# A change to a kernel

A Trainium2 kernel in raw Bass. Each change is traced through the code before it is run; then its result is given, and at the end why.

## The inputs

From the reference program:

~~~python
kernel_name = 'mk_sandwich_d1_jaxref_r4_e9ebc0'
_drawn_inputs = setup_inputs
def setup_inputs(seed: int=0):
    np.random.seed(seed)
    _w = jnp.asarray
    def _L0_attn_setup():
        import jax, jax.numpy as jnp
        import numpy as np
        B, S, HIDDEN = (2, 512, 1024)
        TP = 2
        PART = HIDDEN // TP
        NUM_HEADS = 16 // TP
        HEAD_DIM = PART // NUM_HEADS
        MASKED_BIAS = -10000.0
        key = jax.random.key(seed)
        k_x, k_wq, k_bq, k_wo, k_bo = jax.random.split(key, 5)
        x = jax.random.normal(k_x, (B, S, HIDDEN), dtype=jnp.float32)
        w_qkv = jax.random.normal(k_wq, (3 * PART, HIDDEN), dtype=jnp.float32) * 0.02
        b_qkv = jax.random.normal(k_bq, (3 * PART,), dtype=jnp.float32) * 0.02
        w_o = jax.random.normal(k_wo, (HIDDEN, PART), dtype=jnp.float32) * 0.02
        b_o = jax.random.normal(k_bo, (HIDDEN,), dtype=jnp.float32) * 0.02
        return {'x': x, 'w_qkv': w_qkv, 'b_qkv': b_qkv, 'w_o': w_o, 'b_o': b_o}
    _L0_attn_in = _L0_attn_setup()
    def _L0_ffn_setup():
        import jax, jax.numpy as jnp
        import numpy as np
        RANKS = (8, 16, 32, 64)
        TOPK = 1
        SCALING = 1.0 / 4
        key = jax.random.key(seed)
        ks = jax.random.split(key, 7)
        D_IN, D_OUT, MAX_R, N_RANKS = (1024, 1024, 64, len(RANKS))
        B_, S_ = (4, 512)
        return {'hidden_states': jax.random.normal(ks[0], (B_, S_, D_IN), jnp.float32), 'W': jax.random.normal(ks[1], (D_OUT, D_IN), jnp.float32) * 0.02, 'b': jax.random.normal(ks[2], (D_OUT,), jnp.float32) * 0.02, 'A': jax.random.normal(ks[3], (MAX_R, D_IN), jnp.float32) * 0.02, 'B': jnp.zeros((D_OUT, MAX_R), jnp.float32) + jax.random.normal(ks[4], (D_OUT, MAX_R), jnp.float32) * 0.02, 'gate_w': jax.random.normal(ks[5], (N_RANKS, D_IN), jnp.float32) * 0.02, 'gate_b': jax.random.normal(ks[6], (N_RANKS,), jnp.float32) * 0.02}
    _L0_ffn_in = _L0_ffn_setup()
    _d = {'L0_attn_x': _L0_attn_in['x'], 'L0_attn_w_qkv': _L0_attn_in['w_qkv'], 'L0_attn_b_qkv': _L0_attn_in['b_qkv'], 'L0_attn_w_o': _L0_attn_in['w_o'], 'L0_attn_b_o': _L0_attn_in['b_o'], 'L0_ffn_W': _L0_ffn_in['W'], 'L0_ffn_b': _L0_ffn_in['b'], 'L0_ffn_A': _L0_ffn_in['A'], 'L0_ffn_B': _L0_ffn_in['B'], 'L0_ffn_gate_w': _L0_ffn_in['gate_w'], 'L0_ffn_gate_b': _L0_ffn_in['gate_b']}
    _x0 = _d['L0_attn_x']
    _d['L0_attn_x'] = jax.random.normal(jax.random.fold_in(jax.random.key(seed), 1), (8, 512, 1024), dtype=_x0.dtype)
    del _x0
    return _d
def setup_inputs(seed=0):
    import zlib
    import numpy as np
    out = dict(_drawn_inputs(seed))
    spreads = {}
    factors = {'L0_ffn_b': 3.238, 'L0_ffn_gate_b': 22.242}
    for name, (base, spread) in spreads.items():
        noise = np.random.default_rng([zlib.crc32(name.encode()), seed]).standard_normal(out[name].shape)
        drawn = base * np.exp(spread * noise) if base else spread * noise
        out[name] = jnp.asarray(drawn.astype(out[name].dtype))
    for name, factor in factors.items():
        out[name] = (out[name] * factor).astype(out[name].dtype)
    return out
~~~

## The kernel

This version passes the check below. Parts that the changes do not touch are left out, as marked.

~~~python
from contextlib import ExitStack
import concourse.bass as bass
from concourse import mybir
ALU = mybir.AluOpType
ACT = mybir.ActivationFunctionType
AX = mybir.AxisListType
F32 = mybir.dt.float32
F32R = mybir.dt.float32r
U32 = mybir.dt.uint32
P = 128
EPS = 1e-5
MASKED = -10000.0
class OutputWeights:
    def __init__(self, nc, ctx, NB, S, D, PART, R, NAG):
        def sb(name, shape, dt, c=ctx):
            return c.enter_context(nc.sbuf_tensor(name, shape, dt))
        KD, KV = D // P, PART // P
# ... lines 18 to 36 left out
        self.mv = sb("mv2", [P, 3, 2], F32)
        self.var_eps = sb("var_eps2", [P, 3], F32)
        self.rstd = sb("rstd2", [P, 3], F32)
        self.shift = sb("shift", [P, 3], F32)
        self.xs = sb("xt", [P, 2, D], F32)
        self.floats = 2 * (D // P * NAG + PART // P * D + D) + 3 * 2 * PART + 5 * D
# ... lines 43 to 45 left out
        self.chunks += [("wag", k, wag_raw[:, k, :], self.wagh[:, k, :], self.wagl[:, k, :]) for k in range(KD)]
def vals_tile(valsT, b, i):
# ... lines 48 to 54 stand in the diff
    HD = 64
    NH = PART // HD
    NPAIR = NH // 2
    KD = D // P
    NT = S // P
    assert NT == 4 and NH == 8 and S == 512
    PT_OFF = [0, 512, 896, 1152]
    PT_N = 1280
    PT_GROUP = [(0, 512), (512, 512), (1024, 256)]
# ... lines 64 to 88 stand in the diff
        def sem(name):
            return ctx.enter_context(nc.semaphore(name))
        wh = sb("wh", [P, KD, E], F32R)
# ... lines 92 to 98 stand in the diff
        RAW = 5
        with ExitStack() as early:
            raw = sb("raw", [P, RAW, 2 * PART], F32, early)
            x3 = sb("x3", [P, D], F32, early)
        v = sb("v", [P, NT, NH, 2 * HD], F32R)
# ... lines 104 to 116 left out
        stats = sb("stats", [P, 2, 12], F32)
        mv = sb("mv", [P, 2, 2], F32)
# ... lines 119 to 124 stand in the diff
        hold = sb("hold", [1, 3], F32)
        nm = sb("nm", [P, 2, 4], F32)
# ... lines 127 to 133 left out
        ps_j = [ps_o[:, i, :] for i in range(2)]
        ps_t = [ctx.enter_context(nc.psum_tensor(f"ps_t{i}", [P, 512], F32)) for i in range(2)]
        ps_v = ctx.enter_context(nc.psum_tensor("ps_v", [P, 512], F32))
        x_landed = [sem(f"x_landed{i}") for i in range(NT)]
# ... lines 138 to 140 left out
        w_hi = sem("w_hi")
        w_ready = sem("w_ready")
# ... lines 143 to 148 stand in the diff
        wt_ready = sem("wt_ready")
        j_full = [sem(f"j_full{i}") for i in range(2)]
        j_hi = sem("j_hi")
        j_lo = sem("j_lo")
# ... lines 153 to 168 left out
        next_landed = [sem(f"next_landed{n}") for n in range(len(W.chunks))]
# ... lines 170 to 178 left out
        first_scale = sem("first_scale")
        LOADS = {5: range(0, 4), 6: range(4, 8), 7: range(8, 11), 8: range(11, 13)}
# ... lines 181 to 186 stand in the diff
            ks = W_CHUNKS[n]
# ... lines 188 to 216 stand in the diff
                sp.dma_start(kst[0:HD, p % 2, 1, :, :].bitcast(F32), kst[HD:P, p % 2, 1, :, :].bitcast(F32)).then_inc(k_dup[p % 2], 16)
            def store_vals(h, b):
                sp.wait_ge(vals_ready, 1 + 8 * b + h + 1)
                sp.dma_start(vf[bass.ds(b * PART + h * HD, HD), :], vt[0:HD, :]).then_inc(vals_stored, 16)
            def load_next(n):
                what, k, raw_place, _, _ = W.chunks[n]
                if what == "B":
                    for half in range(2):
                        sp.dma_start(raw_place[half * W.R:(half + 1) * W.R, :], BT[:, :]).then_inc(next_landed[n], 16)
                else:
                    source = woT if what == "wo" else wagT
# ... lines 228 to 244 stand in the diff
                        sp.wait_ge(j_full[j_bank(("q", 3))], j_uses(("q", 3), b))
                        for t in range(2):
                            sp.dma_start(W.vraw[:, t, :, :], vals_tile(valsT, 0, t)).then_inc(v_first_landed, 16)
# ... lines 248 to 250 left out
                    if last and h == 7:
                        sp.dma_start(W.bo_s[:, :], bo.partition_broadcast(P)).then_inc(tiles_landed, 16)
                        sp.dma_start(W.xs[:, 0, :], xf[0:P, :]).then_inc(tiles_landed, 16)
            def load_w(n):
                if n >= RAW:
                    sp.wait_ge(w_ready, n - RAW + 1)
                ks = W_CHUNKS[n]
                if len(ks) == 1:
                    source = wqkvT[ks[0] * P:(ks[0] + 1) * P, 0:2 * PART]
# ... lines 260 to 268 stand in the diff
            sp.dma_start(bv_s[:, :], bv).then_inc(bias_landed, 16)
            for n in range(3, len(W_CHUNKS)):
# ... lines 271 to 273 left out
            with sp.Fori(0, NB - 1) as b:
                body(b, False)
            body(NB - 1, True)
            sp.wait_ge(tiles_landed, 2 * 16)
            for n in range(W.SPLIT_EARLY, len(W.chunks)):
# ... lines 279 to 295 stand in the diff
                pool.tensor_tensor(cw[:, q, :], wm[:, q, :], cnt[:, :], ALU.mult).then_inc(cw_done, 1)
                pool.wait_ge(cw_done, H + 1)
                pool.tensor_tensor(den[:, q, :], cw[:, q, :], acc[:, q, :], ALU.add).then_inc(den_ready, 1)
                pool.wait_ge(rden_ready, H + 1)
                pool.tensor_tensor(wn[:, q, :], wm[:, q, :], rden[:, q, :], ALU.mult).then_inc(wn_done, 1)
                for i in range(NT):
                    at = pr[:, q, S_OFF[i]:S_OFF[i] + (i + 1) * P]
                    last = pool.tensor_scalar(at, at, rden[:, q, i:i + 1], 1.0, ALU.mult, ALU.mult)
# ... lines 304 to 307 left out
                pool.tensor_tensor(Dw[:, :].rearrange("p (i t) -> p i t", i=3),
                                   ident[:, :].unsqueeze(1).to_broadcast([P, 3, P]),
                                   wn[:, q, 0:3].unsqueeze(2).to_broadcast([P, 3, P]), ALU.mult).then_inc(d_ready, 1)
# ... lines 311 to 320 stand in the diff
            pool.memset(mone[:, :], -1.0).then_inc(consts, 1)
            pool.memset(eps[:, :], EPS).then_inc(consts, 1)
            pool.memset(masked[:, :], MASKED).then_inc(consts, 1)
            for i in range(NT):
                pool.memset(cnt[:, i:i + 1], float(S - (i + 1) * P)).then_inc(consts, 1)
# ... lines 326 to 328 left out
            pool.memset(hold[:, 2:3], 0.0).then_inc(vals_stored, 16)
# ... lines 330 to 332 left out
                               pattern=[[-1, P]], channel_multiplier=1).then_inc(consts, 1)
# ... lines 334 to 340 stand in the diff
            for n in POOL_SPLITS:
                _, _, raw_place, hi, lo = W.chunks[n]
                pool.wait_ge(next_hi, n + 1)
                pool.tensor_tensor(lo, raw_place, hi.bitcast(F32), ALU.subtract).then_inc(next_lo_pool, 1)
            pool.wait_ge(first_mv, 1)
            pool.tensor_tensor(W.var_eps[:, 0:1], W.mv[:, 0, 1:2], eps[:, :], ALU.add)
            pool.drain()
            pool.tensor_tensor(W.rstd[:, 0:1], W.var_eps[:, 0:1], mhalf[:, :], ALU.pow)
            pool.drain()
            pool.tensor_scalar(W.shift[:, 0:1], W.mv[:, 0, 0:1], W.rstd[:, 0:1], -1.0, ALU.mult, ALU.mult)\
# ... lines 351 to 371 stand in the diff
                dve.tensor_tensor(PTl[:, o:o + n], ps_t[g % 2][:, 0:n], PTh[:, o:o + n].bitcast(F32),
                                  ALU.subtract).then_inc(t_lo, 1)
            def q_lo(p, b):
                ps = pair_bank("q", p, b)
                dve.wait_ge(j_hi, j_index(("q", p), b) + 1)
# ... lines 377 to 381 left out
                last.then_inc(j_lo, 1)
            def k_lo(p, b):
                ps = pair_bank("k", p, b)
                dve.wait_ge(j_hi, j_index(("k", p), b) + 1)
# ... lines 386 to 391 left out
                last.then_inc(j_lo, 1)
            def v_lo(t, b):
                bank = j_bank(("v", t))
                dve.wait_ge(j_hi, j_index(("v", t), b) + 1)
                dve.tensor_tensor(v[:, t, :, HD:2 * HD], ps_j[bank][:, :].rearrange("p (h c) -> p h c", h=NH),
                                  v[:, t, :, 0:HD].bitcast(F32), ALU.subtract).then_inc(j_lo, 1)
# ... lines 398 to 417 left out
            def vals_sum(h, b):
                H = 8 * b + h
                dve.wait_ge(vlo_done, H + 1)
                dve.wait_ge(vals_stored, 16 + 16 * H)
                dve.scalar_tensor_tensor(out=vt[0:HD, :], in0=ps_v[0:HD, :], scalar=bv_s[:, h:h + 1],
                                         in1=vt[HD:P, :], op0=ALU.add, op1=ALU.add).then_inc(vals_ready, 1)
            def next_low(n):
                _, _, raw_place, hi, lo = W.chunks[n]
                dve.wait_ge(next_hi, n + 1)
                dve.tensor_tensor(lo, raw_place, hi.bitcast(F32), ALU.subtract).then_inc(next_lo, 1)
# ... lines 428 to 431 left out
            def first_attention_out():
                dve.wait_ge(tiles_landed, 32)
                for half in range(2):
                    cols = slice(512 * half, 512 * half + 512)
                    dve.wait_ge(first_out, half + 1)
                    dve.tensor_tensor(W.y[:, cols], ps_j[half][:, :], W.bo_s[:, cols], ALU.add)
                    dve.drain()
                    dve.bn_stats(W.stats[:, 0, 6 * half:6 * half + 6], W.y[:, cols])
                dve.drain()
# ... lines 441 to 448 stand in the diff
                        scores_max(h, b)
# ... lines 450 to 462 stand in the diff
                    if 1 <= h <= NH:
# ... lines 464 to 466 left out
                    if last:
# ... lines 468 to 487 stand in the diff
            dve.wait_ge(consts, 14)
            k_lo(0, 0)
            q_lo(0, 0)
            for n in range(KD + 2, len(W_CHUNKS)):
                split_w(n)
            k_lo(1, 0)
            q_lo(1, 0)
            with dve.Fori(0, NB - 1) as b:
                body(b, False)
# ... lines 497 to 508 stand in the diff
                act.activation(PTh[:, o:o + n], ps_t[g % 2][:, 0:n], ACT.Copy).then_inc(t_hi, 1)
            def masked_spread(h, b):
                act.wait_ge(t_full[1], 2 * (8 * b + h) + 2)
                act.activation(WT[:, :], ps_t[1][:, 0:3 * P], ACT.Copy).then_inc(wt_ready, 1)
            def q_hi(p, b):
                bank, ps = j_bank(("q", p)), pair_bank("q", p, b)
                act.wait_ge(j_full[bank], j_uses(("q", p), b))
# ... lines 516 to 519 left out
                last.then_inc(j_hi, 1)
            def k_hi(p, b):
                bank, ps = j_bank(("k", p)), pair_bank("k", p, b)
                act.wait_ge(j_full[bank], j_uses(("k", p), b))
# ... lines 524 to 527 left out
                last.then_inc(j_hi, 1)
            def v_hi(t, b):
                bank = j_bank(("v", t))
                act.wait_ge(j_full[bank], j_uses(("v", t), b))
                act.activation(v[:, t, :, 0:HD], ps_j[bank][:, :].rearrange("p (h c) -> p h c", h=NH), ACT.Copy)\
                    .then_inc(j_hi, 1)
# ... lines 534 to 542 left out
            def vals_lo_part(h, b):
# ... lines 544 to 546 left out
                act.activation(vt[HD:P, :], ps_v[HD:P, :], ACT.Copy).then_inc(vlo_done, 1)
            def next_high(n):
                what, _, raw_place, hi, _ = W.chunks[n]
                act.wait_ge(next_landed[n], 32 if what == "B" else 16)
                act.activation(hi, raw_place, ACT.Copy).then_inc(next_hi, 1)
# ... lines 552 to 573 stand in the diff
                    if last and h == NH:
                        for n in POOL_SPLITS:
                            next_high(n)
# ... lines 577 to 582 stand in the diff
                    if last and h == 6:
# ... lines 584 to 587 left out
            def split_w(n):
# ... lines 589 to 597 stand in the diff
            act.wait_ge(consts, 14)
            k_hi(0, 0)
            q_hi(0, 0)
            for n in range(KD + 2, len(W_CHUNKS)):
                split_w(n)
            k_hi(1, 0)
            q_hi(1, 0)
# ... lines 605 to 608 left out
        def _(pe):
            def bank_free(entry, b):
# ... lines 611 to 628 stand in the diff
                if 0 in ks and ps is ps_j[bank]:
# ... lines 630 to 637 stand in the diff
                                         skip_group_check=True)
                if KD - 1 in ks:
                    last.then_inc(j_full[bank], 1)
            def project_v(t, b):
                bank = j_bank(("v", t))
                bank_free(("v", t), b)
                for k in range(KD):
                    for xT, w in ((xTh, wh), (xTh, wl), (xTl, wh)):
                        last = pe.matmul(ps_j[bank][:, :], xT[:, k, t * P:(t + 1) * P], w[:, k, 2 * PART:3 * PART],
                                         start=(k == 0 and xT is xTh and w is wh), stop=(k == KD - 1 and xT is xTl))
                last.then_inc(j_full[bank], 1)
            def scores(h, b):
                H, p, s = 8 * b + h, h // 2, h % 2
                if h % 2 == 0:
                    pe.wait_ge(j_lo, j_index(("q", p), b) + 1)
# ... lines 653 to 683 left out
            def values(h, b):
                H = 8 * b + h
                pe.wait_ge(t_lo, 3 * H + 3)
                if h == 0:
                    pe.wait_ge(j_lo, j_index(("v", 3), b) + 1)
                pe.wait_ge(wt_ready, H + 1)
                pe.wait_ge(vals_ready, 1 + H)
                for j in range(NT):
# ... lines 692 to 695 left out
                    if j > 0:
                        last = pe.matmul(ps_v[:, 0:j * P], v[:, j, h, :], WT[:, 0:j * P],
                                         start=False, stop=(j == NT - 1), skip_group_check=True)
                last.then_inc(pv_done, 1)
            def first_output(half):
                pe.wait_ge(next_lo, W.KV)
                pe.wait_ge(v_first_lo, 1)
                for k in range(W.KV):
                    for a, w in ((W.vh, W.woh), (W.vh, W.wol), (W.vl, W.woh)):
                        done = pe.matmul(ps_j[half][:, :], a[:, 0, k, :], w[:, k, 512 * half:512 * half + 512],
# ... lines 706 to 714 stand in the diff
            def body(b, last):
                ahead = () if last else AHEAD
                for h in range(SLOTS):
# ... lines 718 to 734 left out
                    if 1 <= h <= NH:
                        transpose_p(h - 1, 2, b)
# ... lines 737 to 744 stand in the diff
                    project(kind, 0, 0, range(k, k + 1))
            project("k", 1, 0, WHOLE)
            project("q", 1, 0, WHOLE)
# ... lines 748 to 751 left out
def output_phase(nc, x, valsT, vals_stored, ps_o, W, bf, gb, out):
    NB, S, D = x.shape
    PART = valsT.shape[1]
# ... lines 755 to 764 left out
    KD = D // P
    KV = PART // P
    H = 512
    with ExitStack() as ctx:
        def sb(name, shape, dt, c=ctx):
            return c.enter_context(nc.sbuf_tensor(name, shape, dt))
        def sem(name):
            return ctx.enter_context(nc.semaphore(name))
        sb("weights_room", [P, W.floats], F32)
        wagh, wagl, woh, wol, Bh, Bl = W.wagh, W.wagl, W.woh, W.wol, W.Bh, W.Bl
        vraw, vh, vl, xs, bo_s = W.vraw, W.vh, W.vl, W.xs, W.bo_s
        y, z, stats, mv, var_eps, rstd, shift = W.y, W.z, W.stats, W.mv, W.var_eps, W.rstd, W.shift
# ... lines 777 to 790 left out
        mhalf = sb("mhalf2", [P, 1], F32)
        eps = sb("eps2", [P, 1], F32)
# ... lines 793 to 803 left out
        x_landed = [sem(f"xt_landed{i}") for i in range(2)]
        consts = sem("consts2")
        v_hi = sem("v_hi")
# ... lines 807 to 809 left out
        mv_ready = [sem(f"mv_ready{i}") for i in range(3)]
# ... lines 811 to 826 left out
        xf = x.rearrange("b s d -> (b s) d")
# ... lines 828 to 831 left out
        def _(sp):
            def load_v(b, i):
                sp.dma_start(vraw[:, i % 2, :, :], vals_tile(valsT, b, i)).then_inc(v_landed[i % 2], 16)
            def load_x(b, i):
                sp.dma_start(xs[:, i % 2, :], xf[bass.ds(b * S + i * P, P), :]).then_inc(x_landed[i % 2], 16)
            def body(b, last):
                for i in range(4):
                    if not (last and i + 2 > 3):
                        sp.wait_ge(x1_done, 2 * (4 * b + i) + 4)
                        load_x(b, i + 2)
                    if not (last and i + 3 > 3):
                        sp.wait_ge(v_ready, 4 * b + i + 2)
                        load_v(b, i + 3)
                    sp.wait_ge(out_done, 2 + 2 * (4 * b + i + 1))
# ... lines 846 to 996 left out
        def _(act):
# ... lines 998 to 1012 left out
            def x2_high(n):
                for g in range(2):
                    act.wait_ge(x2_full, 2 + 2 * n + g + 1)
                    act.activation(x2Th[:, 4 * g:4 * g + 4, :], ps_x[:, g, :].rearrange("p (k t) -> p k t", k=4),
                                   ACT.Copy).then_inc(x2_hi, 1)
            def v_high(b, i):
# ... lines 1019 to 1021 left out
                act.activation(vh[:, i % 2, :, :], vraw[:, i % 2, :, :], ACT.Copy).then_inc(v_hi, 1)
            def u_transposed(n):
                act.wait_ge(ut_full, n + 1)
                act.activation(uT[:, :], ps_u[:, 0:P], ACT.Copy).then_inc(ut_ready, 1)
# ... lines 1026 to 1043 left out
            def split_w(n):
                _, _, raw_place, hi, lo = W.chunks[n]
                act.activation(hi, raw_place, ACT.Copy).then_inc(w_hi, 1)
# ... lines 1047 to 1054 left out
        def _(pe):
# ... lines 1056 to 1108 left out
            transpose_x2(0)
            pe.wait_ge(w_ready, len(late))
# ... lines 1111 to 1121 stand in the diff
    import numpy as np
    import concourse.bacc as bacc
    from concourse.bass_utils import run_bass_kernel_spmd
    c = np.ascontiguousarray
    x = np.asarray(L0_attn_x)
    b_qkv = np.asarray(L0_attn_b_qkv)
# ... lines 1128 to 1133 stand in the diff
        "woT": c(np.asarray(L0_attn_w_o).T),
        "bo": c(L0_attn_b_o),
        "wagT": c(np.concatenate([np.asarray(L0_ffn_W).T, np.asarray(L0_ffn_A).T, np.asarray(L0_ffn_gate_w).T], axis=1)),
        "bf": c(L0_ffn_b),
        "gb": c(L0_ffn_gate_b),
        "BT": c(np.asarray(L0_ffn_B).T),
    }
    nc = bacc.Bacc("TRN2", target_bir_lowering=False, num_devices=1)
# ... lines 1142 to 1148 stand in the diff
~~~

## The check

Each version is built for the chip and then run in the instruction-level simulator with its race detector on. The run must end, and the outputs must be finite and agree with the reference within bounds. A version can fail by a data race, a semaphore race, a deadlock, NaN or inf, wrong values, a read of memory that it has not written, or a refusal by the build. The simulator fills memory that was never written with NaN and refuses most reads of bytes that still belong to an earlier tile.

## Change 1, to the kernel above

~~~diff
--- before.py
+++ after.py
@@ -48,7 +48,7 @@
     b, i = b + i // 4, i % 4
     return valsT.rearrange("b (k p) t -> b p k t", p=P)[bass.ds(b, 1), :, :, i * P:(i + 1) * P]\
         .rearrange("b p k t -> (b p) k t")
-def attention_phase(nc, x, wqkvT, bqk, bv, valsT, vals_stored, ps_o, W, woT, bo, wagT, BT):
+def attention_phase(nc, x, xT, norms, wqkvT, bqk, bv, valsT, vals_stored, ps_o, W, woT, bo, wagT, BT):
     NB, S, D = x.shape
     E = wqkvT.shape[1]
     PART = E // 3
@@ -64,25 +64,28 @@
     PT_BLOCKS = [(i, j, PT_OFF[j] + (i - j) * P) for j in range(NT) for i in range(j, NT)]
     S_OFF = {3: 0, 2: 512, 0: 896, 1: 1024}
     WHOLE, FIRST, SECOND = range(KD), range(KD // 2), range(KD // 2, KD)
+    THIRDS = range(0, 3), range(3, 5), range(5, KD)
     BETWEEN = [
         ([("v", 0, 0, WHOLE), ("v", 1, 0, WHOLE)], []),
         ([("v", 2, 0, WHOLE)], [("v", 3, 0, WHOLE)]),
         ([("k", 2, 0, WHOLE)], [("q", 2, 0, FIRST)]),
         ([("q", 2, 0, SECOND)], [("k", 3, 0, WHOLE)]),
-        ([("q", 3, 0, WHOLE)], [("x", 0, 1, WHOLE)]),
-        ([("x", 1, 1, WHOLE)], [("x", 2, 1, WHOLE)]),
-        ([("x", 3, 1, WHOLE)], [("k", 0, 1, WHOLE)]),
-        ([("q", 0, 1, FIRST)], [("q", 0, 1, SECOND), ("k", 1, 1, FIRST)]),
-        ([("k", 1, 1, SECOND)], [("q", 1, 1, FIRST)]),
-        ([("q", 1, 1, SECOND)], []),
+        ([("q", 3, 0, WHOLE)], []),
+        ([("k", 0, 1, FIRST)], [("q", 0, 1, FIRST)]),
+        ([("k", 0, 1, SECOND)], [("q", 0, 1, SECOND)]),
+        ([("k", 1, 1, FIRST)], [("k", 1, 1, SECOND)]),
+        ([("q", 1, 1, THIRDS[0])], [("q", 1, 1, THIRDS[1])]),
+        ([("q", 1, 1, THIRDS[2])], []),
     ]
     BETWEEN_LAST = BETWEEN[:2] + [([(kind, p, 0, FIRST)], [(kind, p, 0, SECOND)])
                                   for kind, p in (("k", 2), ("q", 2), ("k", 3), ("q", 3))] + 4 * [([], [])]
     BARE = 6
     SLOTS = len(BETWEEN)
     AHEAD = (3, 4, 5, 6)
-    EARLY = [("x", t, g) for t in range(NT) for g in range(2)] + [("k", 0), ("q", 0), ("k", 1), ("q", 1)]
+    EARLY = [("k", 0), ("q", 0), ("k", 1), ("q", 1)]
     NOW = [("v", 0), ("v", 1), ("v", 2), ("v", 3), ("k", 2), ("q", 2), ("k", 3), ("q", 3)]
+    ENTRIES = EARLY + NOW
+    NC = 4
     with ExitStack() as ctx:
         def sb(name, shape, dt, c=ctx):
             return c.enter_context(nc.sbuf_tensor(name, shape, dt))
@@ -92,7 +95,9 @@
         wl = sb("wl", [P, KD, E], F32R)
         xTh = sb("xTh", [P, KD, S], F32R)
         xTl = sb("xTl", [P, KD, S], F32R)
-        xs = sb("xs", [P, 3, D], F32)
+        room = sb("x_room", [P, 3, D], F32)
+        xc = room[:, 0:2, :].rearrange("p a (b t) -> p (a b) t", b=2)
+        mr = room[:, 2, :].rearrange("p (q t) -> p q t", q=2)
         assert W.floats - D <= 2 * KD * (E + S) + 3 * D
         qst = sb("qst", [P, 2, 2, S], F32R)
         kst = sb("kst", [P, 2, 2, 2, S], F32R)
@@ -119,6 +124,7 @@
         var_eps = sb("var_eps", [P, 2], F32)
         rstd = sb("rstd", [P, 2], F32)
         nmean = sb("nmean", [P, 2], F32)
+        ms = sb("ms", [P, 2, NT], F32)
         mhalf = sb("mhalf", [P, 1], F32)
         mone = sb("mone", [P, 1], F32)
         eps = sb("eps", [P, 1], F32)
@@ -143,6 +149,15 @@
         mv_ready = sem("mv_ready")
         ve_done = sem("ve_done")
         xn_ready = sem("xn_ready")
+        x_full = [sem(f"x_full{i}") for i in range(2)]
+        x_hi = sem("x_hi")
+        x_lo = sem("x_lo")
+        tile_landed = [sem(f"tile_landed{i}") for i in range(2)]
+        chunk_landed = [sem(f"chunk_landed{i}") for i in range(NC)]
+        norms_stored = sem("norms_stored")
+        norms_landed = sem("norms_landed")
+        centred = sem("centred")
+        chunk_ready = sem("chunk_ready")
         t_full = [sem(f"t_full{i}") for i in range(2)]
         t_hi = sem("t_hi")
         t_lo = sem("t_lo")
@@ -181,6 +196,7 @@
         SPLITS = {6: range(0, 2), 7: range(2, 4)}
         POOL_SPLITS = range(4, W.SPLIT_EARLY)
         xf = x.rearrange("b s d -> (b s) d")
+        xTf = xT.rearrange("b d s -> (b d) s")
         vf = valsT.rearrange("b c t -> (b c) t")
         W_CHUNKS = [[k] for k in range(KD)] + [[k, k + 1] for k in range(0, KD, 2)]
         def w_chunk(n, t):
@@ -188,29 +204,33 @@
             return t[:, ks[0], 0:2 * PART] if len(ks) == 1 else t[:, ks[0]:ks[0] + 2, 2 * PART:3 * PART]
         def raw_chunk(n):
             return raw[:, n % RAW, :] if n < KD else raw[:, n % RAW, :].rearrange("p (k c) -> p k c", k=2)
-        def x_tile(t, b):
-            if t == 3 and isinstance(b, int) and b == 0:
-                return x3
-            return xs[:, t % 3, :]
-        def x_bank(t, g, b):
-            return (ps_t if isinstance(b, int) and b == 0 and t % 2 else ps_j)[g]
+        def x_tile(t):
+            return x3[:, :] if t == 3 else room[:, t, :]
+        def x_bank(t, g):
+            return (ps_t if t % 2 else ps_j)[g]
         def pair_bank(kind, p, b):
             return ps_t[0] if (kind, p) == ("k", 1) and isinstance(b, int) and b == 0 else ps_j[j_bank((kind, p))]
         def j_index(entry, b):
-            if entry in EARLY:
-                return 20 * b + EARLY.index(entry)
-            return 20 * b + len(EARLY) + NOW.index(entry)
+            return len(ENTRIES) * b + ENTRIES.index(entry)
         def j_bank(entry):
             return j_index(entry, 0) % 2
         def j_uses(entry, b):
-            return 10 * b + j_index(entry, 0) // 2 + 1
+            return len(ENTRIES) // 2 * b + j_index(entry, 0) // 2 + 1
+        def x_chunk(k):
+            return xc[:, k % NC, :]
+        def x_count(k, b):
+            return KD * b + k + 1
         def between(h, part, b, last):
             return [(kind, p, b + ahead, ks) for kind, p, ahead, ks in (BETWEEN_LAST if last else BETWEEN)[h][part]]
         block = ctx.enter_context(nc.Block())
         @block.sync
         def _(sp):
-            def load_x(t, b):
-                sp.dma_start(x_tile(t, b)[:, :], xf[bass.ds(b * S + t * P, P), :]).then_inc(x_landed[t], 16)
+            def load_x(t):
+                sp.dma_start(x_tile(t), xf[t * P:(t + 1) * P, :]).then_inc(x_landed[t], 16)
+            def load_tile(t, b):
+                sp.dma_start(room[:, t % 2, :], xf[bass.ds(b * S + t * P, P), :]).then_inc(tile_landed[t % 2], 16)
+            def load_chunk(k, b):
+                sp.dma_start(x_chunk(k), xTf[bass.ds(b * D + k * P, P), :]).then_inc(chunk_landed[k % NC], 16)
             def dup_k(p, b):
                 sp.wait_ge(j_lo, j_index(("k", p), b) + 1)
                 sp.dma_start(kst[HD:P, p % 2, 0, :, :].bitcast(F32), kst[0:HD, p % 2, 0, :, :].bitcast(F32)).then_inc(k_dup[p % 2], 16)
@@ -228,17 +248,31 @@
                     sp.dma_start(raw_place, source[k * P:(k + 1) * P, :]).then_inc(next_landed[n], 16)
             def body(b, last):
                 if not last:
-                    sp.wait_ge(j_lo, j_index(("x", 3, 1), b) + 1)
-                    for t in range(3):
-                        load_x(t, b + 1)
+                    sp.wait_ge(x_lo, x_count(KD - 1, b))
+                    for t in range(2):
+                        load_tile(t, b + 1)
                 for h in range(SLOTS):
+                    if h == 1 and not last:
+                        for t in range(2, NT):
+                            sp.wait_ge(mv_ready, NT * (b + 1) + t - 1)
+                            load_tile(t, b + 1)
+                    if h == 2 and not last:
+                        sp.wait_ge(xn_ready, NT * (b + 1) + NT)
+                        with nc.allow_non_contiguous_dma(reason="a column of each tile becomes a row"):
+                            sp.dma_start(norms.rearrange("(q t p) -> p q t", q=2, t=NT), ms[:, :, :])\
+                                .then_inc(norms_stored, 16)
+                        for k in range(NC):
+                            load_chunk(k, b + 1)
+                        sp.wait_ge(norms_stored, 16 * (b + 1))
+                        sp.dma_start(room[:, 2, :], norms.partition_broadcast(P)).then_inc(norms_landed, 16)
+                    if h == 5 and not last:
+                        for k in range(NC, KD):
+                            sp.wait_ge(x_lo, x_count(k - NC, b + 1))
+                            load_chunk(k, b + 1)
                     if h >= 2:
                         store_vals(h - 2, b)
                     if h in (2, 4):
                         dup_k(h // 2 + 1, b)
-                    if h == 4 and not last:
-                        sp.wait_ge(j_full[1], j_uses(("x", 0, 1), b + 1))
-                        load_x(3, b + 1)
                     if h in (7, 8) and not last:
                         dup_k(h - 7, b + 1)
                     if last and h == 5:
@@ -260,9 +294,8 @@
                 else:
                     source = wqkvT[ks[0] * P:(ks[0] + 2) * P, 2 * PART:3 * PART].rearrange("(k p) c -> p k c", p=P)
                 sp.dma_start(raw_chunk(n), source).then_inc(w_landed[n % RAW], 16)
-            for t in range(3):
-                load_x(t, 0)
-            load_x(3, 0)
+            for t in range(NT):
+                load_x(t)
             for n in range(3):
                 load_w(n)
             sp.dma_start(bqk_s[:, :], bqk).then_inc(bias_landed, 16)
@@ -279,17 +312,32 @@
                 sp.wait_ge(next_landed[n], 16)
         @block.gpsimd
         def _(pool):
-            def layernorm(t, b):
-                n, q = 4 * b + t, t % 2
+            def layernorm(t):
+                q = t % 2
+                pool.wait_ge(mv_ready, t + 1)
+                pool.tensor_tensor(var_eps[:, q:q + 1], mv[:, q, 1:2], eps[:, :], ALU.add).then_inc(ve_done, 1)
+                pool.tensor_tensor(nmean[:, q:q + 1], mv[:, q, 0:1], mone[:, :], ALU.mult).then_inc(ve_done, 1)
+                pool.wait_ge(ve_done, 2 * t + 2)
+                pool.tensor_tensor(rstd[:, q:q + 1], var_eps[:, q:q + 1], mhalf[:, :], ALU.pow)
+                pool.drain()
+                at = x_tile(t)
+                pool.tensor_scalar(at, at, nmean[:, q:q + 1], rstd[:, q:q + 1], ALU.add, ALU.mult)\
+                    .then_inc(xn_ready, 1)
+            def norm(t, b):
+                n, q = NT * b + t, t % 2
                 pool.wait_ge(mv_ready, n + 1)
                 pool.tensor_tensor(var_eps[:, q:q + 1], mv[:, q, 1:2], eps[:, :], ALU.add).then_inc(ve_done, 1)
-                pool.tensor_tensor(nmean[:, q:q + 1], mv[:, q, 0:1], mone[:, :], ALU.mult)
-                pool.wait_ge(ve_done, n + 1)
-                pool.tensor_tensor(rstd[:, q:q + 1], var_eps[:, q:q + 1], mhalf[:, :], ALU.pow)
-                pool.drain()
-                at = x_tile(t, b)[:, :]
-                pool.tensor_scalar(at, at, nmean[:, q:q + 1], rstd[:, q:q + 1], ALU.add, ALU.mult)\
-                    .then_inc(xn_ready, 1)
+                pool.tensor_tensor(ms[:, 0, t:t + 1], mv[:, q, 0:1], mone[:, :], ALU.mult).then_inc(ve_done, 1)
+                pool.wait_ge(ve_done, 2 * n + 2)
+                pool.tensor_tensor(ms[:, 1, t:t + 1], var_eps[:, q:q + 1], mhalf[:, :], ALU.pow).then_inc(xn_ready, 1)
+            def centre(k, b):
+                if k == 0:
+                    pool.wait_ge(norms_landed, 16 * b)
+                pool.wait_ge(chunk_landed[k % NC], 16 * (KD // NC) * (b - 1) + 16 * (k // NC + 1))
+                pool.tensor_tensor(x_chunk(k), x_chunk(k), mr[:, 0, :], ALU.add).then_inc(centred, 1)
+            def scale(k, b):
+                pool.wait_ge(centred, KD * (b - 1) + k + 1)
+                pool.tensor_tensor(x_chunk(k), x_chunk(k), mr[:, 1, :], ALU.mult).then_inc(chunk_ready, 1)
             def normalise(h, b):
                 H, q = 8 * b + h, h % 2
                 pool.wait_ge(exp_done, H + 1)
@@ -311,10 +359,19 @@
             def body(b, last):
                 for h in range(NH):
                     if h == 5 and not last:
-                        layernorm(3, b + 1)
+                        centre(4, b + 1)
+                        centre(5, b + 1)
                     normalise(h, b)
-                    if h < 3 and not last:
-                        layernorm(h, b + 1)
+                    if h < 2 and not last:
+                        norm(2 * h, b + 1)
+                        norm(2 * h + 1, b + 1)
+                    if h in (2, 3) and not last:
+                        for act_on in (centre, scale):
+                            act_on(2 * h - 4, b + 1)
+                            act_on(2 * h - 3, b + 1)
+                    if h == 5 and not last:
+                        centre(6, b + 1)
+                        centre(7, b + 1)
             pool.memset(ident[:, :], 0.0).then_inc(consts, 1)
             pool.memset(maskf[:, :], 0.0).then_inc(consts, 1)
             pool.memset(mhalf[:, :], -0.5).then_inc(consts, 1)
@@ -334,7 +391,7 @@
             pool.affine_select(out=maskf[:, :], in_=maskf[:, :], compare_op=ALU.is_ge, fill=1.0, base=0,
                                pattern=[[-1, P]], channel_multiplier=1).then_inc(consts, 1)
             for t in range(NT):
-                layernorm(t, 0)
+                layernorm(t)
             with pool.Fori(0, NB - 1) as b:
                 body(b, False)
             body(NB - 1, True)
@@ -351,21 +408,33 @@
                 .then_inc(first_scale, 1)
         @block.vector
         def _(dve):
-            def layernorm_stats(t, b):
-                q, at = t % 2, x_tile(t, b)
-                dve.wait_ge(x_landed[t], 16 * (b + 1))
-                if not (isinstance(b, int) and 4 * b + t < 2):
-                    dve.wait_ge(xn_ready, 4 * b + t - 1)
+            def statistics(t, at):
+                q = t % 2
                 for i in range(2):
                     dve.bn_stats(stats[:, q, 6 * i:6 * i + 6], at[:, 512 * i:512 * i + 512])
                 dve.drain()
                 dve.bn_aggr(mv[:, q, :], stats[:, q, :]).then_inc(mv_ready, 1)
-            def x_lo(t, b):
+            def first_stats(t):
+                dve.wait_ge(x_landed[t], 16)
+                if t >= 2:
+                    dve.wait_ge(xn_ready, t - 1)
+                statistics(t, x_tile(t))
+            def layernorm_stats(t, b):
+                dve.wait_ge(tile_landed[t % 2], 32 * (b - 1) + 16 * (t // 2 + 1))
+                dve.wait_ge(xn_ready, NT * b + t - 1)
+                statistics(t, room[:, t % 2, :])
+            def first_lo(t):
                 for g in range(2):
-                    dve.wait_ge(j_hi, j_index(("x", t, g), b) + 1)
+                    dve.wait_ge(x_hi, 2 * t + g + 1)
                     at = (slice(None), slice(4 * g, 4 * g + 4), slice(t * P, (t + 1) * P))
-                    dve.tensor_tensor(xTl[at], x_bank(t, g, b)[:, :].rearrange("p (k t) -> p k t", k=4),
-                                      xTh[at].bitcast(F32), ALU.subtract).then_inc(j_lo, 1)
+                    dve.tensor_tensor(xTl[at], x_bank(t, g)[:, :].rearrange("p (k t) -> p k t", k=4),
+                                      xTh[at].bitcast(F32), ALU.subtract).then_inc(x_lo, 1)
+            def scale(k, b):
+                dve.wait_ge(centred, KD * (b - 1) + k + 1)
+                dve.tensor_tensor(x_chunk(k), x_chunk(k), mr[:, 1, :], ALU.mult).then_inc(chunk_ready, 1)
+            def chunk_lo(k, b):
+                dve.wait_ge(x_hi, x_count(k, b))
+                dve.tensor_tensor(xTl[:, k, :], x_chunk(k), xTh[:, k, :].bitcast(F32), ALU.subtract).then_inc(x_lo, 1)
             def p_lo(h, g, b):
                 o, n = PT_GROUP[g]
                 dve.wait_ge(t_hi, 3 * (8 * b + h) + g + 1)
@@ -441,8 +510,8 @@
                 dve.bn_aggr(W.mv[:, 0, :], W.stats[:, 0, :]).then_inc(first_mv, 1)
             def lows(h, part, b, last):
                 for kind, p, row, ks in between(h, part, b, last):
-                    if ks is not FIRST:
-                        {"q": q_lo, "k": k_lo, "v": v_lo, "x": x_lo}[kind](p, row)
+                    if KD - 1 in ks:
+                        {"q": q_lo, "k": k_lo, "v": v_lo}[kind](p, row)
             def body(b, last):
                 for h in range(SLOTS):
                     if h < NH:
@@ -450,13 +519,20 @@
                     lows(h, 0, b, last)
                     if last and h == 9:
                         first_attention_out()
-                    if h == 5 and not last:
-                        layernorm_stats(3, b + 1)
+                    if h == 6 and not last:
+                        for k in range(6, KD):
+                            chunk_lo(k, b + 1)
                     if h >= 2:
                         vals_sum(h - 2, b)
                     if 1 <= h <= NH:
                         for g in range(2):
                             p_lo(h - 1, g, b)
+                    if h == 4 and not last:
+                        for k in range(2):
+                            chunk_lo(k, b + 1)
+                    if h == 5 and not last:
+                        for k in (4, 5):
+                            scale(k, b + 1)
                     if h < NH:
                         reciprocal(h, b)
                     lows(h, 1, b, last)
@@ -468,20 +544,27 @@
                         for n in SPLITS.get(h, ()):
                             next_low(n)
                     if not last:
-                        if h < 3:
-                            layernorm_stats(h, b + 1)
+                        if h < 2:
+                            layernorm_stats(2 * h, b + 1)
+                            layernorm_stats(2 * h + 1, b + 1)
+                        if h == 4:
+                            for k in range(2, NC):
+                                chunk_lo(k, b + 1)
+                        if h == 5:
+                            for k in (4, 5):
+                                chunk_lo(k, b + 1)
+                            for k in (6, 7):
+                                scale(k, b + 1)
             def split_w(n):
                 dve.wait_ge(w_hi, n + 1)
                 dve.tensor_tensor(w_chunk(n, wl), raw_chunk(n), w_chunk(n, wh).bitcast(F32), ALU.subtract)\
                     .then_inc(w_ready, 1)
+            for t in range(NT):
+                first_stats(t)
             for t in range(3):
-                layernorm_stats(t, 0)
-            layernorm_stats(3, 0)
-            x_lo(0, 0)
-            x_lo(1, 0)
-            x_lo(2, 0)
+                first_lo(t)
             split_w(0)
-            x_lo(3, 0)
+            first_lo(3)
             for n in range(1, KD + 2):
                 split_w(n)
             dve.wait_ge(bias_landed, 32)
@@ -497,12 +580,17 @@
             body(NB - 1, True)
         @block.scalar
         def _(act):
-            def x_hi(t, b):
+            def first_hi(t):
                 for g in range(2):
-                    act.wait_ge(j_full[g], j_uses(("x", t, g), b))
+                    act.wait_ge(x_full[g], t + 1)
                     act.activation(xTh[:, 4 * g:4 * g + 4, t * P:(t + 1) * P],
-                                   x_bank(t, g, b)[:, :].rearrange("p (k t) -> p k t", k=4), ACT.Copy)\
-                        .then_inc(j_hi, 1)
+                                   x_bank(t, g)[:, :].rearrange("p (k t) -> p k t", k=4), ACT.Copy)\
+                        .then_inc(x_hi, 1)
+            def chunk_hi(k, b):
+                if k == 0:
+                    act.wait_ge(j_full[j_bank(("q", 3))], j_uses(("q", 3), b - 1))
+                act.wait_ge(chunk_ready, KD * (b - 1) + k + 1)
+                act.activation(xTh[:, k, :], x_chunk(k), ACT.Copy).then_inc(x_hi, 1)
             def p_hi(h, g, b):
                 o, n = PT_GROUP[g]
                 act.wait_ge(t_full[g % 2], 2 * (8 * b + h) + g // 2 + 1)
@@ -552,22 +640,27 @@
             def first_vals_high():
                 act.wait_ge(v_first_landed, 32)
                 act.activation(W.vh[:, :, :, :], W.vraw[:, :, :, :], ACT.Copy).then_inc(v_first_hi, 1)
-            def highs(h, part, b, last, kinds="qkvx"):
+            def highs(h, part, b, last):
                 for kind, p, row, ks in between(h, part, b, last):
-                    if ks is not FIRST and kind in kinds:
-                        {"q": q_hi, "k": k_hi, "v": v_hi, "x": x_hi}[kind](p, row)
+                    if KD - 1 in ks:
+                        {"q": q_hi, "k": k_hi, "v": v_hi}[kind](p, row)
             def body(b, last):
                 for h in range(SLOTS):
                     bare = last and h >= BARE
-                    highs(h, 0, b, last, "x")
                     if h < NH and not bare:
                         exps(h, b)
-                    highs(h, 0, b, last, "qkv")
+                    highs(h, 0, b, last)
+                    if h == 6 and not last:
+                        for k in range(6, KD):
+                            chunk_hi(k, b + 1)
                     if h >= 2:
                         vals_lo_part(h - 2, b)
                     if 1 <= h <= NH:
                         for g in range(2):
                             p_hi(h - 1, g, b)
+                    if h == 4 and not last:
+                        for k in range(2):
+                            chunk_hi(k, b + 1)
                     if h < NH and bare:
                         exps(h, b)
                     highs(h, 1, b, last)
@@ -577,6 +670,12 @@
                     if 1 <= h <= NH:
                         p_hi(h - 1, 2, b)
                         masked_spread(h - 1, b)
+                    if h == 4 and not last:
+                        for k in range(2, NC):
+                            chunk_hi(k, b + 1)
+                    if h == 5 and not last:
+                        for k in (4, 5):
+                            chunk_hi(k, b + 1)
                     if last and h == 9:
                         act.wait_ge(first_scale, 1)
                         act.activation(W.z[:, :], W.y[:, :], ACT.Identity, scale=W.rstd[:, 0:1], bias=W.shift[:, 0:1])
@@ -589,9 +688,9 @@
                 act.wait_ge(w_landed[n % RAW], 16 * (n // RAW + 1))
                 act.activation(w_chunk(n, wh), raw_chunk(n), ACT.Copy).then_inc(w_hi, 1)
             for t in range(3):
-                x_hi(t, 0)
+                first_hi(t)
             split_w(0)
-            x_hi(3, 0)
+            first_hi(3)
             for n in range(1, KD + 2):
                 split_w(n)
             act.wait_ge(bias_landed, 32)
@@ -611,18 +710,16 @@
                 n = j_index(entry, b)
                 if not (isinstance(n, int) and n < 2):
                     pe.wait_ge(j_lo, n - 1)
-            def transpose_x(t, b):
-                at = x_tile(t, b)
-                pe.wait_ge(xn_ready, 4 * b + t + 1)
+            def transpose_x(t):
+                at = x_tile(t)
+                pe.wait_ge(xn_ready, t + 1)
                 for g in range(2):
-                    if not (isinstance(b, int) and b == 0):
-                        bank_free(("x", t, g), b)
-                    elif t >= 2:
-                        pe.wait_ge(j_lo, 2 * t + g - 3)
+                    if t >= 2:
+                        pe.wait_ge(x_lo, 2 * t + g - 3)
                     for k in range(4):
-                        last = pe.transpose(x_bank(t, g, b)[:, k * P:(k + 1) * P],
+                        last = pe.transpose(x_bank(t, g)[:, k * P:(k + 1) * P],
                                             at[:, (4 * g + k) * P:(4 * g + k + 1) * P], ident[:, :])
-                    last.then_inc(j_full[g], 1)
+                    last.then_inc(x_full[g], 1)
             def project(kind, p, b, ks):
                 bank = j_bank((kind, p))
                 ps = pair_bank(kind, p, b)
@@ -630,8 +727,8 @@
                     bank_free((kind, p), b)
                 c = (kind == "k") * PART + p * P
                 for k in ks:
-                    if (kind, p) == ("k", 0) and k in (0, 4):
-                        pe.wait_ge(j_lo, j_index(("x", 3, k // 4), b) + 1)
+                    if (kind, p) == ("k", 0) and not (isinstance(b, int) and b == 0):
+                        pe.wait_ge(x_lo, x_count(k, b))
                     for w, xT in ((wh, xTh), (wh, xTl), (wl, xTh)):
                         last = pe.matmul(ps[:, :], w[:, k, c:c + P], xT[:, k, :],
                                          start=(k == 0 and w is wh and xT is xTh), stop=(k == KD - 1 and w is wl),
@@ -706,9 +803,7 @@
                                          start=(k == 0 and a is W.vh and w is W.woh), stop=(k == W.KV - 1 and a is W.vl))
                 done.then_inc(first_out, 1)
             def step(kind, p, b, ks):
-                if kind == "x":
-                    transpose_x(p, b)
-                elif kind == "v":
+                if kind == "v":
                     project_v(p, b)
                 else:
                     project(kind, p, b, ks)
@@ -737,8 +832,8 @@
                         transpose_p(h - 1, 3, b)
             pe.wait_ge(consts, 14)
             for t in range(NT):
-                transpose_x(t, 0)
-            pe.wait_ge(j_lo, len(EARLY) - 4)
+                transpose_x(t)
+            pe.wait_ge(x_lo, x_count(KD - 1, 0))
             for k in range(KD):
                 pe.wait_ge(w_ready, k + 1)
                 for kind in ("k", "q"):
@@ -1111,11 +1206,11 @@
             with pe.Fori(0, NB - 1) as b:
                 body(b, False)
             body(NB - 1, True)
-def build(nc, valsT, out, x, wqkvT, bqk, bv, woT, bo, wagT, bf, gb, BT):
+def build(nc, valsT, norms, out, x, xT, wqkvT, bqk, bv, woT, bo, wagT, bf, gb, BT):
     with ExitStack() as room:
         W = OutputWeights(nc, room, *x.shape, woT.shape[0], BT.shape[0], wagT.shape[1])
     with nc.semaphore("vals_stored") as vals_stored, nc.psum_tensor("ps_o", [P, 2, 512], F32) as ps_o:
-        attention_phase(nc, x, wqkvT, bqk, bv, valsT, vals_stored, ps_o, W, woT, bo, wagT, BT)
+        attention_phase(nc, x, xT, norms, wqkvT, bqk, bv, valsT, vals_stored, ps_o, W, woT, bo, wagT, BT)
         output_phase(nc, x, valsT, vals_stored, ps_o, W, bf, gb, out)
 def kernel(L0_attn_x, L0_attn_w_qkv, L0_attn_b_qkv, L0_attn_w_o, L0_attn_b_o, L0_ffn_W, L0_ffn_b, L0_ffn_A,
            L0_ffn_B, L0_ffn_gate_w, L0_ffn_gate_b):
@@ -1128,6 +1223,7 @@
     part = b_qkv.shape[0] // 3
     arrays = {
         "x": c(x),
+        "xT": c(x.transpose(0, 2, 1)),
         "wqkvT": c(np.asarray(L0_attn_w_qkv).T),
         "bqk": c(b_qkv[:2 * part].reshape(-1, P).T),
         "bv": c(b_qkv[2 * part:].reshape(-1, 64).T),
@@ -1142,7 +1238,8 @@
     aps = {k: nc.dram_tensor(f"in_{k}", a.shape, mybir.dt.from_np(a.dtype), kind="ExternalInput").ap()
            for k, a in arrays.items()}
     valsT = nc.dram_tensor("valsT", (x.shape[0], part, x.shape[1]), F32, kind="Internal").ap()
+    norms = nc.dram_tensor("norms", (2 * x.shape[1],), F32, kind="Internal").ap()
     out = nc.dram_tensor("out", x.shape, F32, kind="ExternalOutput").ap()
-    build(nc, valsT, out, **aps)
+    build(nc, valsT, norms, out, **aps)
     r = run_bass_kernel_spmd(nc, [{f"in_{k}": a for k, a in arrays.items()}], core_ids=[0])
     return r.results[0]["out"]
~~~

### Trace

1. The hunks, in order.
- Signature: gains `xT` and `norms`.
- Tables: `BETWEEN` drops the "x" entries and moves k0, q0, k1, q1 of the next row over slots 5 to 9. `EARLY` shrinks to 4, `ENTRIES` has 12, `NC = 4`.
- Buffers: `xs` becomes `room` [P,3,D], with views `xc` (four 512-column chunks) and `mr` (-mean, rstd rows); `ms` [P,2,4] is new.
- Semaphores: `x_full`, `x_hi`, `x_lo`, `tile_landed`, `chunk_landed`, `norms_stored`, `norms_landed`, `centred`, `chunk_ready`.
- Index helpers: 12 per row, 6 uses per bank.
- SP: tile, norms and chunk loads.
- Pool: `norm`, `centre`, `scale`.
- DVE: `first_stats`, `first_lo`, `scale`, `chunk_lo`, placed in slots 4, 5, 6.
- ACT: `first_hi`, `chunk_hi`, in slots 4, 5, 6.
- PE: `transpose_x` only for row 0; `project` of k0 waits on `x_lo` per k.
- Host: array `xT`, internal DRAM `norms` of 2·512 floats.

2. Indices. k0, q0, k1, q1 are 0 to 3, v0..v3 are 4 to 7, k2, q2, k3, q3 are 8 to 11, so k stays in bank 0 and q in bank 1. For q3, `j_uses` gives 6b+6, the sixth use of bank 1 in that row. `bank_free` for q0 of row 1 has n = 13 and waits `j_lo` ≥ 12, which is q3 of row 0. With x counted on `x_full`, `x_hi` and `x_lo`, no stale increment remains on `j_full`. The indices agree.

3. Row 0. `transpose_x(t)` uses `ps_j` for even t and `ps_t` for odd t. At t = 2, g = 0 it waits `x_lo` ≥ 1, the release of tile 0's bank 0; at t = 3, g = 1 it waits 4, tile 1's second bank. `first_lo` raises `x_lo` eight times, and the PE waits `x_count(7, 0)` = 8. Row 0 closes.

4. Is `room` reused too early? SP waits `x_lo` ≥ 8b+8 before `load_tile(0)` and `load_tile(1)`. For b = 0 that means every transposed bank was split, so the transposes have read their tiles. Tile 2 waits `mv_ready` ≥ 4(b+1)+1, tile 0's statistics. The DVE had itself waited for tile 0 to land, so only one DMA per `tile_landed` semaphore is in flight. Chunks 0 to 3 go over the tiles after `xn_ready` ≥ 4(b+1)+4, which follows all four `bn_aggr`. Closed.

5. Norms. `norm` raises `ve_done` twice per tile and waits 2n+2, so `xn_ready` implies both columns of `ms`. The store writes q·512+t·128+p, and `mr` splits the 1024 broadcast floats at 512, so the layout matches. SP waits `norms_stored` before reading `norms` back, the semaphore wait that the Trainium skill's DMA page requires between dependent DMAs. The next overwrite of `ms` follows Pool's `norms_landed` wait. Closed.

6. Can mixed increments on `chunk_ready` satisfy a wait wrongly? Pool raises it for k = 0 to 3, DVE for 4 to 7. DVE's `scale(4)` waits `centred` for k = 4, and `centre(4)` stands behind `scale(3)` on Pool's queue, with `normalise(4)` and its own semaphore waits between. The ACT wait for k = 3 is therefore met by Pool's fourth increment. No fault shows there.

7. Are `xTh` and `xTl` overwritten while row b is still projected? `chunk_hi(0, b+1)` waits `j_full` for q3 of row b, the last projection of that row, and `chunk_lo` follows `x_hi`. Closed.

8. Slots 4 and 5, b = 0. ACT and DVE split chunks 0 and 1, then 2 and 3, in slot 4, so `x_lo` goes from 8 to 12. SP in slot 5 waits `x_lo` ≥ 9, 10, 11, 12 and loads chunks 4 to 7. Pool centres 4 and 5 before `normalise(5)`, 6 and 7 after it. DVE scales 4 and 5, later runs `chunk_lo(4)` and `chunk_lo(5)`, and scales 6 and 7. At the end of DVE's slot 5, `x_lo` is 14.

9. Slot 6, b = 0. Part 0 is `([("k", 0, 1, SECOND)]`, so row 1's k0 finishes there with k = 4..7. In `project`, `pe.wait_ge(x_lo, x_count(k, b))` asks 13, 14, 15, 16 for these. The row argument is `b + 1` of the loop variable, not the integer 0, so the wait is emitted. Only `last` of the part holding k = 7 raises `j_full[0]`, and it stands after the wait for 16.

10. Who supplies 15 and 16? `chunk_lo(6)` and `chunk_lo(7)`, on DVE under `if h == 6 and not last`. That block stands after `lows(h, 0, b, last)`. Since 7 is in SECOND, `lows(6, 0)` calls `k_lo(0, b+1)`, whose printed wait is `dve.wait_ge(j_hi, j_index(("k", p), b) + 1)`: 13 for row 1. Row 0's twelve entries supply 12, so the thirteenth must come from row 1's k0.

11. Could ACT supply that thirteenth without the PE? `highs(6, 0)` calls `k_hi(0, b+1)`, which waits `j_full[0]` ≥ `j_uses(("k", 0), 1)` = 7. Bank 0 has six uses in row 0, so the seventh is row 1's k0 with all eight k. ACT's own `chunk_hi(6)` and `chunk_hi(7)` also come after `highs(6, 0)`, so `x_hi` cannot reach 15 either.

12. Could an omitted line raise `x_lo`? Every definition that raises it, `first_lo` and `chunk_lo`, is printed, and the calls for k = 6, 7 are those of slot 6. Wherever the PE places part 0 within its slot, the ring holds: DVE waits for ACT's `j_hi`, ACT for PE's `j_full[0]`, PE for `x_lo` ≥ 15, and DVE's increment is queued behind its wait. Each engine issues in program order, so nothing passes the blocked wait.

13. Remaining places. q1 in thirds covers 0–2, 3–4, 5–7 and frees its bank once. `xT` is contiguous [b, d, s], and `load_chunk` takes 128 rows of 512. `ms` adds 32 bytes per partition, and the new Pool operands are all in SBUF. These hold.

14. Weighing. The earlier slots of the first loop trip show no race and no unwritten read. The ring in slot 6 is met on every schedule, in trip b = 0. The forecast is that the run stops there with PE, ACT and DVE waiting on each other.

Verdict before the run: it deadlocks (chance of passing: 3 in 100).

### Result

The version deadlocked.

~~~text
DeadlockException: Deadlock detected!
simulate(): machine quiescent with 21 timeline(s) still parked — deadlock:
  core 0 I-1177: parked on SemWait { wait: SyncWait { sync_type: semaphore, id: 138, ant_name: Some("j_hi"), wait_mode: sem_ge_reg, wait_value: None, wait_reg: Some("DVE_tmp_1174") }, receive_overhead_ns: 7 }
  core 0 I-1770: parked on SemWait { wait: SyncWait { sync_type: semaphore, id: 136, ant_name: Some("j_full0"), wait_mode: sem_ge_reg, wait_value: None, wait_reg: Some("Activation_tmp_1767") }, receive_overhead_ns: 8 }
  core 0 I-2735: parked on SemWait { wait: SyncWait { sync_type: semaphore, id: 120, ant_name: Some("x_lo"), wait_mode: sem_ge_reg, wait_value: None, wait_reg: Some("PE_tmp_2732") }, receive_overhead_ns: 29 }
[cut]
~~~

## Trying a fix

Steps 10 to 12 found this ring: in the cut message, I-1177 is DVE on `j_hi`, I-1770 ACT on `j_full0`, I-2735 PE on `x_lo`. Chunks 6 and 7 must be split before slot 6; the end of slot 5 holds wherever PE places `scores(6)`.

~~~diff
--- before.py
+++ after.py
@@ -520,7 +520,4 @@
                     if last and h == 9:
                         first_attention_out()
-                    if h == 6 and not last:
-                        for k in range(6, KD):
-                            chunk_lo(k, b + 1)
                     if h >= 2:
                         vals_sum(h - 2, b)
@@ -556,4 +553,6 @@
                             for k in (6, 7):
                                 scale(k, b + 1)
+                            for k in (6, 7):
+                                chunk_lo(k, b + 1)
             def split_w(n):
                 dve.wait_ge(w_hi, n + 1)
@@ -651,7 +650,4 @@
                         exps(h, b)
                     highs(h, 0, b, last)
-                    if h == 6 and not last:
-                        for k in range(6, KD):
-                            chunk_hi(k, b + 1)
                     if h >= 2:
                         vals_lo_part(h - 2, b)
@@ -675,5 +671,5 @@
                             chunk_hi(k, b + 1)
                     if h == 5 and not last:
-                        for k in (4, 5):
+                        for k in range(NC, KD):
                             chunk_hi(k, b + 1)
                     if last and h == 9:
~~~

In slot 5 ACT splits chunks 4 to 7 in order, and DVE scales 6 and 7 only after `chunk_lo(5)`, so `x_lo` reaches 16 before either engine waits for row 1's k0. The new ACT wait rests on Pool's `normalise(5)`, whose exponentials and reciprocal come earlier. Counts and space are unchanged. The remaining risk is a race or wrong value in the later slots, never reached so far; it looks small. Chance of passing: 82 in 100.

The patched version passed the check.

The pass confirms that the ring is gone and that the later slots hold; the patched version was not run on a chip. "Chunks 6 and 7 must be split before slot 6" is too strong: their blocks need only precede `highs(6, 0)` and `lows(6, 0)`. That rests on the PE issuing `scores(6)` ahead of part 0 of slot 6, in lines that are left out; the message fits it, since DVE and ACT were parked past `scores_max(6)` and `exps(6)`. The bodies of `exps` and `reciprocal` and part of `normalise` are left out too, so what the try says of `normalise(5)` rests on the printed calls and on the pass. The patch cures the fault and keeps the change, but gives up letting `exps(6)` and `scores_max(6)` start ahead of these splits. Neither engine's move was run alone.

## Why change 1 failed

An in-order engine must issue what a product still needs before it waits for that product, and here that holds for the highs on ACT and the lows on DVE alike. Before the change, every "x" entry preceded k0 in `EARLY` and in `BETWEEN`, so its split was queued first. A chip would hang too: the Trainium skill's PSUM page calls the ScalarE and VectorE queues strict FIFO.

The trace in hindsight. The forecast before the first run was right. Steps 9 to 12 decided it, and their counts recount correctly from the printed helpers. Step 12's "Wherever the PE places part 0 within its slot" covers left-out lines of the PE body without guessing at them. The pass of the patched version bears out, for the simulator, the norms round trip of step 5 and the orderings of steps 6 and 7.

To carry over. When a change interleaves the work that feeds a product with the consumers of that product, check on each in-order engine that the last of the feeding work is issued before any wait that needs the finished product.
